# A change to a kernel

A Trainium2 kernel in raw Bass. Each change is traced through the code before it is run; then its result is given, and at the end why.

## The kernel

This version passes the check below.

~~~python
from contextlib import ExitStack
import concourse.bass as bass
from concourse import mybir
F32 = mybir.dt.float32
BF16 = mybir.dt.bfloat16
I32 = mybir.dt.int32
ALU = mybir.AluOpType
ACT = mybir.ActivationFunctionType
AX = mybir.AxisListType
P = 128
BLOCKS = 4
CHAINS = 2
PER = BLOCKS // CHAINS
RING = 20
HALF = RING // 2
GROUP = 4
AHEAD = 4
PINNED = 1.0e30
def gru(nc: bass.Bass, item_seq, emb, W, U, b_i, b_r, Wout, bout, out):
    BATCH, STEPS = item_seq.shape
    ITEMS, D = emb.shape
    GATES = W.shape[1]
    CLASSES = Wout.shape[1]
    COLS = PER * P
    assert D == P and GATES == 3 * D and BATCH == BLOCKS * P and STEPS % RING == 0
    TURNS = STEPS // RING
    TILES = ITEMS // P
    REST = ITEMS - TILES * P
    GROUPS = TILES // GROUP
    assert TILES == GROUPS * GROUP + 1 and 0 < REST < P and GROUPS % AHEAD == 0
    table = nc.dram_tensor("table", [ITEMS + 1, GATES], F32, kind="Internal").ap()
    table_tiles = table[0:TILES * P, :].rearrange("(p j) n -> p j n", j=TILES)
    emb_tiles = emb[0:TILES * P, :].rearrange("(p j) d -> p j d", j=TILES)
    with ExitStack() as ctx:
        def sb(name, shape, dt=F32):
            return ctx.enter_context(nc.sbuf_tensor(name, shape, dt))
        def sem(name):
            return ctx.enter_context(nc.semaphore(name))
        def per_chain(name):
            return [sem(f"{name}{c}") for c in range(CHAINS)]
        raw = sb("raw", [P, RING, BLOCKS, D])
        ring = sb("ring", [P, RING, BLOCKS, GATES])
        emb_in = [ring[:, q, :, :].rearrange("p a b -> p (a b)")[:, 0:GROUP * D] for q in range(AHEAD)]
        emb_t = [ring[:, AHEAD + q, :, :].rearrange("p a b -> p (a b)")[:, 0:GROUP * D] for q in range(2)]
        proj = [ring[:, AHEAD + 2 + q, :, :] for q in range(2)]
        seq = sb("seq", [P, BLOCKS, STEPS], I32)
        row_f = sb("row_f", [P, BLOCKS, STEPS])
        pad_f = sb("pad_f", [P, BLOCKS, STEPS])
        row_raw = sb("row_raw", [P, RING, BLOCKS], I32)
        row_table = sb("row_table", [P, STEPS, BLOCKS], I32)
        row_now = sb("row_now", [P, 2, HALF * BLOCKS], I32)
        pin = sb("pin", [P, RING, BLOCKS], BF16)
        pad_row = sb("pad_row", [1, GATES])
        ident = sb("ident", [P, P])
        ident_bf = sb("ident_bf", [P, P], BF16)
        W_sb = sb("W_sb", [P, GATES])
        U_sb = sb("U_sb", [P, GATES])
        Wout_sb = sb("Wout_sb", [P, CLASSES])
        bout_sb = sb("bout_sb", [P, CLASSES])
        bi = sb("bi", [P, 3])
        br = sb("br", [P, 3])
        b_gates = sb("b_gates", [P, 2])
        b_keep = sb("b_keep", [P, 1])
        h = [sb(f"h{c}", [P, COLS]) for c in range(CHAINS)]
        x_t = [sb(f"x_t{c}", [P, COLS]) for c in range(CHAINS)]
        r = [sb(f"r{c}", [P, COLS]) for c in range(CHAINS)]
        z = [sb(f"z{c}", [P, COLS]) for c in range(CHAINS)]
        one_z = [sb(f"one_z{c}", [P, COLS]) for c in range(CHAINS)]
        rh = [sb(f"rh{c}", [P, COLS]) for c in range(CHAINS)]
        pre = [sb(f"pre{c}", [P, COLS]) for c in range(CHAINS)]
        cand = [sb(f"cand{c}", [P, COLS]) for c in range(CHAINS)]
        zh = [sb(f"zh{c}", [P, COLS]) for c in range(CHAINS)]
        zc = [sb(f"zc{c}", [P, COLS]) for c in range(CHAINS)]
        logits = sb("logits", [P, BLOCKS, CLASSES])
        probs = sb("probs", [P, BLOCKS, CLASSES])
        top = sb("top", [P, BLOCKS])
        neg_top = sb("neg_top", [P, BLOCKS])
        total = sb("total", [P, BLOCKS])
        inv_total = sb("inv_total", [P, BLOCKS])
        bank = [ctx.enter_context(nc.psum_tensor(f"bank{i}", [P, 512], F32)) for i in range(8)]
        reset_bank = [bank[2], bank[5]]
        update_bank = [bank[3], bank[6]]
        cand_bank = [bank[4], bank[7]]
        x_bank = bank[0:2]
        emb_bank = bank[0:2]
        proj_bank = bank[2:6]
        s_seq = sem("seq_loaded")
        s_w = sem("weights_loaded")
        s_const = sem("constants_ready")
        s_ident0 = sem("ident_zeroed")
        s_ident = sem("ident_ready")
        s_idx = sem("index_steps")
        s_raw_rows = sem("raw_rows_ready")
        s_table_rows = sem("table_rows_ready")
        s_bias = sem("biases_ready")
        s_emb = [sem(f"emb_loaded{q}") for q in range(AHEAD)]
        s_embt = sem("emb_transposed")
        s_embc = sem("emb_t_copied")
        s_proj = sem("projected")
        s_pact = sem("proj_copied_scalar")
        s_pdve = sem("proj_copied_vector")
        s_store = [sem(f"table_stored{q}") for q in range(2)]
        s_padrow = sem("pad_row_stored")
        s_now = [sem(f"rows_staged{q}") for q in range(2)]
        s_slot = [per_chain(f"slot{s}_gathered") for s in range(RING)]
        s_free = per_chain("slots_free")
        s_paced = sem("gathers_paced")
        s_xt = per_chain("x_transposed")
        s_xc = per_chain("x_t_copied")
        s_reset = per_chain("reset_summed")
        s_update = per_chain("update_summed")
        s_cand = per_chain("cand_summed")
        s_r = per_chain("r_ready")
        s_z = per_chain("z_ready")
        s_zz = per_chain("one_z_ready")
        s_rh = per_chain("rh_ready")
        s_pre = per_chain("pre_ready")
        s_tanh = per_chain("cand_ready")
        s_zc = per_chain("zc_ready")
        s_h = per_chain("h_ready")
        s_logit_ps = sem("logits_summed")
        s_logit = sem("logits_ready")
        s_top = sem("top_ready")
        s_ntop = sem("neg_top_ready")
        s_exp = sem("exp_ready")
        s_inv = sem("inv_ready")
        s_prob = sem("probs_ready")
        s_out = sem("out_stored")
        block = ctx.enter_context(nc.Block())
        def over_groups(eng, batch):
            batch(0)
            with eng.Fori(1, GROUPS // AHEAD - 1) as n:
                batch(n * AHEAD)
            batch(GROUPS - AHEAD)
        @block.sync
        def _(sp):
            sp.dma_start(seq[:, :, :], item_seq.rearrange("(k p) t -> p k t", p=P)).then_inc(s_seq, 16)
            def load_emb(g, q):
                sp.dma_start(emb_in[q].rearrange("p (j d) -> p j d", d=D),
                             emb_tiles[:, bass.ds(g * GROUP, GROUP), :]).then_inc(s_emb[q], 16)
            load_emb(0, 0)
            sp.dma_start(W_sb[:, :], W).then_inc(s_w, 16)
            for q in range(1, AHEAD):
                load_emb(q, q)
            sp.dma_start(U_sb[:, :], U).then_inc(s_w, 16)
            sp.dma_start(bi[:, :], b_i).then_inc(s_w, 16)
            sp.dma_start(br[:, :], b_r).then_inc(s_w, 16)
            sp.dma_start(Wout_sb[:, :], Wout).then_inc(s_w, 16)
            sp.dma_start(bout_sb[:, :], bout.partition_broadcast(P)).then_inc(s_w, 16)
            sp.wait_ge(s_const, 1)
            sp.dma_start(table[ITEMS:ITEMS + 1, :], pad_row[:, :]).then_inc(s_padrow, 16)
            def store(g, p):
                sp.wait_ge(s_pact, (g + 1) * (GROUP // 2))
                sp.wait_ge(s_pdve, (g + 1) * (GROUP // 2))
                sp.dma_start(table_tiles[:, bass.ds(g * GROUP, GROUP), :], proj[p]).then_inc(s_store[p], 16)
            def batch(g):
                for q in range(AHEAD):
                    sp.wait_ge(s_embt, g + q + 1)
                    if not isinstance(g, int) or g + q + AHEAD < GROUPS:
                        load_emb(g + q + AHEAD, q)
                    elif g + q + AHEAD == GROUPS:
                        sp.dma_start(emb_in[0][:, 0:D], emb_tiles[:, TILES - 1, :]).then_inc(s_emb[0], 16)
                        sp.dma_start(emb_in[0][0:REST, D:2 * D], emb[TILES * P:ITEMS, :]).then_inc(s_emb[0], 16)
                    store(g + q, q % 2)
            over_groups(sp, batch)
            sp.wait_ge(s_pact, GROUPS * (GROUP // 2) + 1)
            sp.dma_start(table_tiles[:, TILES - 1, :], proj[0][:, 0, :]).then_inc(s_store[0], 16)
            sp.wait_ge(s_pdve, GROUPS * (GROUP // 2) + 1)
            sp.dma_start(table[TILES * P:ITEMS, :], proj[0][0:REST, 1, :]).then_inc(s_store[0], 16)
            def stage_rows(turn, q):
                sp.dma_start(row_now[:, q, :],
                             row_table[:, :, :].rearrange("p t k -> p (t k)")[
                                 :, bass.ds((turn * RING + q * HALF) * BLOCKS, HALF * BLOCKS)]
                             ).then_inc(s_now[q], 16)
            sp.wait_ge(s_table_rows, 1)
            stage_rows(1, 0)
            stage_rows(1, 1)
            with sp.Fori(2, TURNS) as turn:
                for q in range(2):
                    for s in range(q * HALF, (q + 1) * HALF):
                        for c in range(CHAINS):
                            sp.wait_ge(s_slot[s][c], turn * (16 * PER))
                    stage_rows(turn, q)
            sp.wait_ge(s_prob, BLOCKS)
            sp.dma_start(out.rearrange("(k p) n -> p k n", p=P), probs[:, :, :]).then_inc(s_out, 16)
            sp.wait_ge(s_out, 16)
        @block.gpsimd
        def _(pool):
            pool.memset(ident[:, :], 0.0).then_inc(s_ident0, 1)
            pool.wait_ge(s_ident0, 1)
            pool.affine_select(out=ident[:, :], in_=ident[:, :], compare_op=ALU.not_equal, fill=1.0,
                               base=0, pattern=[[-1, P]], channel_multiplier=1).then_inc(s_ident, 1)
            def gather(s, k, dst, src, rows):
                pool.indirect_dma_start(dst, None, src, bass.IndirectOffsetOnAxis(rows, 0)
                                        ).then_inc(s_slot[s][k // PER], 16)
            pool.wait_ge(s_raw_rows, 1)
            for s in range(RING):
                for k in range(BLOCKS):
                    gather(s, k, raw[:, s, k, :], emb, row_raw[:, s, k:k + 1])
            pool.wait_ge(s_store[0], 16 * (GROUPS // 2 + 2))
            pool.wait_ge(s_store[1], 16 * (GROUPS // 2))
            pool.wait_ge(s_padrow, 16)
            for s in range(RING):
                for c in range(CHAINS):
                    pool.wait_ge(s_slot[s][c], 16 * PER)
            with pool.Fori(1, TURNS) as turn:
                for s in range(RING):
                    if s % HALF == 0:
                        pool.wait_ge(s_now[s // HALF], turn * 16)
                    for c in range(CHAINS):
                        pool.wait_ge(s_free[c], (turn - 1) * RING + s + 1)
                        pool.sem_inc(s_paced, 1)
                        for k in range(c * PER, (c + 1) * PER):
                            i = (s % HALF) * BLOCKS + k
                            gather(s, k, ring[:, s, k, :], table, row_now[:, s // HALF, i:i + 1])
        @block.tensor
        def _(pe):
            def transpose_group(g, q, tiles=GROUP):
                if tiles == GROUP:
                    pe.wait_ge(s_emb[q], (g - q) * (16 // AHEAD) + 16)
                else:
                    pe.wait_ge(s_emb[q], 16 * (GROUPS // AHEAD + 2))
                if not isinstance(g, int) or g >= 2:
                    pe.wait_ge(s_embc, g - 1)
                for j in range(tiles):
                    n = P if tiles == GROUP or j == 0 else REST
                    last = pe.matmul(emb_bank[q % 2][:, j * P:j * P + n], emb_in[q][0:n, j * D:(j + 1) * D],
                                     ident[0:n, 0:n], start=(j == 0), stop=True, is_transpose=True,
                                     skip_group_check=True)
                last.then_inc(s_embt, 1)
            def project_group(g, p, tiles=GROUP):
                pe.wait_ge(s_embc, g + 1)
                for j in range(tiles):
                    n = P if tiles == GROUP or j == 0 else REST
                    if not isinstance(g, int) or g >= 1:
                        pe.wait_ge((s_pact, s_pdve)[j % 2], (g - 1) * (GROUP // 2) + j // 2 + 1)
                    pe.matmul(proj_bank[j][0:n, 0:GATES], emb_t[p][:, j * P:j * P + n], W_sb[:, :],
                              start=True, stop=True).then_inc(s_proj, 1)
            pe.wait_ge(s_ident, 1)
            transpose_group(0, 0)
            pe.wait_ge(s_w, 16 * 6)
            def batch(g):
                for q in range(AHEAD):
                    if isinstance(g, int) and g + q + 1 == GROUPS:
                        transpose_group(GROUPS, 0, 2)
                    else:
                        transpose_group(g + q + 1, (q + 1) % AHEAD)
                    project_group(g + q, q % 2)
            over_groups(pe, batch)
            project_group(GROUPS, 0, 2)
            def transpose_x(t, c):
                pe.wait_ge(s_slot[t][c], 16 * PER)
                for b in range(PER):
                    last = pe.matmul(x_bank[c][:, b * P:(b + 1) * P], raw[:, t, c * PER + b, :],
                                     ident[:, :], start=(b == 0), stop=True, is_transpose=True,
                                     skip_group_check=True)
                last.then_inc(s_xt[c], 1)
            def wait_banks(t, c):
                pe.wait_ge(s_zz[c], t)
                pe.wait_ge(s_pre[c], t)
            def project_x(t, c):
                pe.wait_ge(s_xc[c], t + 1)
                if t > 0:
                    wait_banks(t, c)
                pe.matmul(reset_bank[c][:, 0:COLS], W_sb[:, D:2 * D], x_t[c][:, :], start=True,
                          stop=False, skip_group_check=True)
                pe.matmul(cand_bank[c][:, COLS:2 * COLS], W_sb[:, 2 * D:3 * D], x_t[c][:, :],
                          start=True, stop=False, skip_group_check=True)
                pe.matmul(update_bank[c][:, 0:COLS], W_sb[:, 0:D], x_t[c][:, :], start=True,
                          stop=False, skip_group_check=True)
                for b in range(PER):
                    k = c * PER + b
                    pe.matmul(update_bank[c][:, b * P:(b + 1) * P], pin[:, t, k:k + 1].broadcast_to([P, P]),
                              ident_bf[:, :], start=False, stop=False, skip_group_check=True)
            def transpose_rows(turn, s, c):
                pe.wait_ge(s_slot[s][c], (turn + 1) * (16 * PER))
                wait_banks(turn * RING + s, c)
                for dst, col, g in ((reset_bank[c], 0, 1), (cand_bank[c], COLS, 2), (update_bank[c], 0, 0)):
                    for b in range(PER):
                        last = pe.matmul(dst[:, col + b * P:col + (b + 1) * P],
                                         ring[:, s, c * PER + b, g * D:(g + 1) * D], ident[:, :],
                                         start=(b == 0), stop=False, is_transpose=True,
                                         skip_group_check=True)
                last.then_inc(s_free[c], 1)
            def recur(t, c):
                pe.wait_ge(s_h[c], t + 1)
                pe.matmul(reset_bank[c][:, 0:COLS], U_sb[:, D:2 * D], h[c][:, :], start=False,
                          stop=True, skip_group_check=True).then_inc(s_reset[c], 1)
                pe.matmul(cand_bank[c][:, 0:COLS], U_sb[:, 2 * D:3 * D], h[c][:, :], start=False,
                          stop=True, skip_group_check=True).then_inc(s_cand[c], 1)
                pe.matmul(update_bank[c][:, 0:COLS], U_sb[:, 0:D], h[c][:, :], start=False,
                          stop=True, skip_group_check=True).then_inc(s_update[c], 1)
            pe.wait_ge(s_pact, GROUPS * (GROUP // 2) + 1)
            pe.wait_ge(s_pdve, GROUPS * (GROUP // 2) + 1)
            pe.wait_ge(s_bias, 1)
            for c in range(CHAINS):
                transpose_x(0, c)
            for t in range(RING):
                for c in range(CHAINS):
                    project_x(t, c)
                    recur(t, c)
                    if t + 1 < RING:
                        transpose_x(t + 1, c)
            with pe.Fori(1, TURNS) as turn:
                for s in range(RING):
                    for c in range(CHAINS):
                        transpose_rows(turn, s, c)
                        recur(turn * RING + s, c)
            for k in range(BLOCKS):
                c, b = k // PER, k % PER
                if b == 0:
                    pe.wait_ge(s_h[c], STEPS + 1)
                last = pe.matmul(bank[0][:, k * CLASSES:(k + 1) * CLASSES], h[c][:, b * P:(b + 1) * P],
                                 Wout_sb[:, :], start=(k == 0), stop=True, skip_group_check=True)
            last.then_inc(s_logit_ps, 1)
        @block.scalar
        def _(act):
            def copy_proj(g, p, j):
                act.wait_ge(s_proj, g * GROUP + j + 1)
                if not isinstance(g, int) or g >= 2:
                    act.wait_ge(s_store[p], (g - p) * 8)
                act.copy(proj[p][:, j, :], proj_bank[j][:, 0:GATES]).then_inc(s_pact, 1)
            def batch(g):
                for q in range(AHEAD):
                    for j in range(0, GROUP, 2):
                        copy_proj(g + q, q % 2, j)
            over_groups(act, batch)
            copy_proj(GROUPS, 0, 0)
            def copy_x(t, c):
                act.wait_ge(s_xt[c], t + 1)
                act.copy(x_t[c][:, :], x_bank[c][:, 0:COLS]).then_inc(s_xc[c], 1)
            def gates(t, c):
                act.wait_ge(s_reset[c], t + 1)
                act.activation(r[c][:, :], reset_bank[c][:, 0:COLS], ACT.Sigmoid,
                               bias=b_gates[:, 1:2]).then_inc(s_r[c], 1)
                act.wait_ge(s_update[c], t + 1)
                act.activation(z[c][:, :], update_bank[c][:, 0:COLS], ACT.Sigmoid,
                               bias=b_gates[:, 0:1]).then_inc(s_z[c], 1)
                act.activation(one_z[c][:, :], update_bank[c][:, 0:COLS], ACT.Sigmoid,
                               bias=b_keep[:, 0:1], scale=-1.0).then_inc(s_zz[c], 1)
            def candidate(t, c):
                act.wait_ge(s_pre[c], t + 1)
                act.activation(cand[c][:, :], pre[c][:, :], ACT.Tanh, bias=bi[:, 2:3]).then_inc(s_tanh[c], 1)
            act.wait_ge(s_bias, 1)
            for c in range(CHAINS):
                copy_x(0, c)
            for t in range(RING):
                for c in range(CHAINS):
                    gates(t, c)
                    if t + 1 < RING:
                        copy_x(t + 1, c)
                    candidate(t, c)
            with act.Fori(1, TURNS) as turn:
                for s in range(RING):
                    for c in range(CHAINS):
                        gates(turn * RING + s, c)
                        candidate(turn * RING + s, c)
            act.wait_ge(s_ntop, 1)
            for k in range(BLOCKS):
                act.activation(probs[:, k, :], logits[:, k, :], ACT.Exp, bias=neg_top[:, k:k + 1],
                               accum_out=total[:, k:k + 1]).then_inc(s_exp, 1)
        @block.vector
        def _(dve):
            dve.memset(pad_row[:, :], 0.0).then_inc(s_idx, 1)
            for c in range(CHAINS):
                dve.memset(h[c][:, :], 0.0).then_inc(s_h[c], 1)
                dve.sem_inc(s_free[c], RING)
            dve.wait_ge(s_idx, 1)
            dve.memset(pad_row[:, 0:D], PINNED).then_inc(s_const, 1)
            dve.wait_ge(s_seq, 16)
            dve.tensor_scalar(row_f[:, :, :], seq[:, :, :], 0.0, float(ITEMS), ALU.is_lt, ALU.mult).then_inc(s_idx, 1)
            dve.wait_ge(s_idx, 2)
            dve.tensor_tensor(row_f[:, :, :], row_f[:, :, :], seq[:, :, :], ALU.add).then_inc(s_idx, 1)
            dve.wait_ge(s_idx, 3)
            dve.tensor_scalar(row_f[:, :, :], row_f[:, :, :], 0.0, float(ITEMS - 1), ALU.max, ALU.min).then_inc(s_idx, 1)
            dve.wait_ge(s_idx, 4)
            dve.tensor_copy(row_raw[:, :, :], row_f[:, :, 0:RING].rearrange("p k t -> p t k")).then_inc(s_raw_rows, 1)
            dve.tensor_scalar(pad_f[:, :, :], seq[:, :, :], 0.0, float(ITEMS), ALU.is_equal, ALU.mult).then_inc(s_idx, 1)
            dve.wait_ge(s_idx, 5)
            dve.tensor_tensor(row_table[:, :, :], row_f[:, :, :].rearrange("p k t -> p t k"),
                              pad_f[:, :, :].rearrange("p k t -> p t k"), ALU.add).then_inc(s_table_rows, 1)
            dve.tensor_scalar(pin[:, :, :], pad_f[:, :, 0:RING].rearrange("p k t -> p t k"), PINNED / ITEMS,
                              None, ALU.mult)
            dve.wait_ge(s_w, 16 * 6)
            dve.tensor_tensor(b_gates[:, :], bi[:, 0:2], br[:, 0:2], ALU.add).then_inc(s_idx, 1)
            dve.wait_ge(s_idx, 6)
            dve.tensor_scalar(b_keep[:, :], b_gates[:, 0:1], -1.0, None, ALU.mult)
            dve.wait_ge(s_ident, 1)
            dve.tensor_copy(ident_bf[:, :], ident[:, :]).then_inc(s_bias, 1)
            def copy_emb(g, p, cols=GROUP * P):
                dve.wait_ge(s_embt, g + 1)
                if not isinstance(g, int) or g >= 2:
                    dve.wait_ge(s_proj, (g - 1) * GROUP)
                dve.tensor_copy(emb_t[p][:, 0:cols], emb_bank[p][:, 0:cols]).then_inc(s_embc, 1)
            def copy_proj(g, p, j, n=P):
                dve.wait_ge(s_proj, g * GROUP + j + 1)
                if not isinstance(g, int) or g >= 2:
                    dve.wait_ge(s_store[p], (g - p) * 8)
                dve.tensor_copy(proj[p][0:n, j, :], proj_bank[j][0:n, 0:GATES]).then_inc(s_pdve, 1)
            copy_emb(0, 0)
            def batch(g):
                for q in range(AHEAD):
                    if isinstance(g, int) and g + q + 1 == GROUPS:
                        copy_emb(GROUPS, 0, P + REST)
                    else:
                        copy_emb(g + q + 1, (q + 1) % 2)
                    for j in range(1, GROUP, 2):
                        copy_proj(g + q, q % 2, j)
            over_groups(dve, batch)
            copy_proj(GROUPS, 0, 1, REST)
            def reset_h(t, c):
                dve.wait_ge(s_cand[c], t + 1)
                dve.wait_ge(s_r[c], t + 1)
                dve.scalar_tensor_tensor(out=rh[c][:, :], in0=cand_bank[c][:, 0:COLS],
                                         scalar=br[:, 2:3], in1=r[c][:, :], op0=ALU.add,
                                         op1=ALU.mult).then_inc(s_rh[c], 1)
            def add_x(t, c):
                dve.wait_ge(s_rh[c], t + 1)
                dve.tensor_tensor(pre[c][:, :], rh[c][:, :], cand_bank[c][:, COLS:2 * COLS],
                                  ALU.add).then_inc(s_pre[c], 1)
            def kept(t, c):
                dve.wait_ge(s_z[c], t + 1)
                dve.tensor_tensor(zh[c][:, :], z[c][:, :], h[c][:, :], ALU.mult)
            def added(t, c):
                dve.wait_ge(s_tanh[c], t + 1)
                dve.tensor_tensor(zc[c][:, :], one_z[c][:, :], cand[c][:, :], ALU.mult).then_inc(s_zc[c], 1)
            def new_h(t, c):
                dve.wait_ge(s_zc[c], t + 1)
                dve.tensor_tensor(h[c][:, :], zh[c][:, :], zc[c][:, :], ALU.add).then_inc(s_h[c], 1)
            def half_step(t, c, t_other):
                if t_other is not None:
                    added(t_other, 1 - c)
                reset_h(t, c)
                if t_other is not None:
                    new_h(t_other, 1 - c)
                add_x(t, c)
                kept(t, c)
            for t in range(RING):
                half_step(t, 0, t - 1 if t else None)
                half_step(t, 1, t)
            with dve.Fori(1, TURNS) as turn:
                for s in range(RING):
                    t = turn * RING + s
                    half_step(t, 0, t - 1)
                    half_step(t, 1, t)
            added(STEPS - 1, 1)
            new_h(STEPS - 1, 1)
            dve.wait_ge(s_logit_ps, 1)
            for k in range(BLOCKS):
                dve.tensor_tensor(logits[:, k, :], bank[0][:, k * CLASSES:(k + 1) * CLASSES],
                                  bout_sb[:, :], ALU.add).then_inc(s_logit, 1)
            dve.wait_ge(s_logit, BLOCKS)
            dve.tensor_reduce(top[:, :], logits[:, :, :], AX.X, ALU.max).then_inc(s_top, 1)
            dve.wait_ge(s_top, 1)
            dve.tensor_scalar(neg_top[:, :], top[:, :], -1.0, None, ALU.mult).then_inc(s_ntop, 1)
            dve.wait_ge(s_exp, BLOCKS)
            dve.reciprocal(inv_total[:, :], total[:, :]).then_inc(s_inv, 1)
            dve.wait_ge(s_inv, 1)
            for k in range(BLOCKS):
                dve.tensor_scalar(probs[:, k, :], probs[:, k, :], inv_total[:, k:k + 1], None,
                                  ALU.mult).then_inc(s_prob, 1)
_INS = ["r_item_seq", "L0_rec_emb", "L0_rec_W", "L0_rec_U", "L0_rec_b_i", "L0_rec_b_r", "L0_rec_Wout", "L0_rec_bout"]
def kernel(**inputs):
    import numpy as np
    import concourse.bacc as bacc
    from concourse.bass_utils import run_bass_kernel_spmd as run
    nc = bacc.Bacc("TRN2", target_bir_lowering=False, num_devices=1)
    arrays, args = {}, []
    for name in _INS:
        a = np.asarray(inputs[name])
        if name in ("L0_rec_b_i", "L0_rec_b_r"):
            a = a.reshape(3, -1).T
        a = np.ascontiguousarray(a)
        arrays[f"in_{name}"] = a
        args.append(nc.dram_tensor(f"in_{name}", a.shape, mybir.dt.from_np(a.dtype), kind="ExternalInput").ap())
    shape = (inputs["r_item_seq"].shape[0], inputs["L0_rec_Wout"].shape[1])
    out = nc.dram_tensor("out_probs", shape, F32, kind="ExternalOutput").ap()
    gru(nc, *args, out)
    return run(nc, [arrays], core_ids=[0]).results[0]["out_probs"]
~~~

## The check

Each version is built for the chip and then run in the instruction-level simulator with its race detector on. The run must end, and the outputs must be finite and agree with the reference within bounds. A version can fail by a data race, a semaphore race, a deadlock, NaN or inf, wrong values, a read of memory that it has not written, or a refusal by the build. The simulator fills memory that was never written with NaN and refuses most reads of bytes that still belong to an earlier tile.

## Change 1, to the kernel above

~~~diff
--- before.py
+++ after.py
@@ -2,7 +2,6 @@
 import concourse.bass as bass
 from concourse import mybir
 F32 = mybir.dt.float32
-BF16 = mybir.dt.bfloat16
 I32 = mybir.dt.int32
 ALU = mybir.AluOpType
 ACT = mybir.ActivationFunctionType
@@ -11,7 +10,7 @@
 BLOCKS = 4
 CHAINS = 2
 PER = BLOCKS // CHAINS
-RING = 20
+RING = 8
 HALF = RING // 2
 GROUP = 4
 AHEAD = 4
@@ -38,21 +37,17 @@
             return ctx.enter_context(nc.semaphore(name))
         def per_chain(name):
             return [sem(f"{name}{c}") for c in range(CHAINS)]
-        raw = sb("raw", [P, RING, BLOCKS, D])
+        emb_in = [sb(f"emb_in{q}", [P, GROUP * D]) for q in range(AHEAD)]
+        emb_t = [sb(f"emb_t{p}", [P, GROUP * D]) for p in range(2)]
+        proj = [sb(f"proj{p}", [P, GROUP, GATES]) for p in range(2)]
         ring = sb("ring", [P, RING, BLOCKS, GATES])
-        emb_in = [ring[:, q, :, :].rearrange("p a b -> p (a b)")[:, 0:GROUP * D] for q in range(AHEAD)]
-        emb_t = [ring[:, AHEAD + q, :, :].rearrange("p a b -> p (a b)")[:, 0:GROUP * D] for q in range(2)]
-        proj = [ring[:, AHEAD + 2 + q, :, :] for q in range(2)]
         seq = sb("seq", [P, BLOCKS, STEPS], I32)
         row_f = sb("row_f", [P, BLOCKS, STEPS])
         pad_f = sb("pad_f", [P, BLOCKS, STEPS])
-        row_raw = sb("row_raw", [P, RING, BLOCKS], I32)
         row_table = sb("row_table", [P, STEPS, BLOCKS], I32)
         row_now = sb("row_now", [P, 2, HALF * BLOCKS], I32)
-        pin = sb("pin", [P, RING, BLOCKS], BF16)
         pad_row = sb("pad_row", [1, GATES])
         ident = sb("ident", [P, P])
-        ident_bf = sb("ident_bf", [P, P], BF16)
         W_sb = sb("W_sb", [P, GATES])
         U_sb = sb("U_sb", [P, GATES])
         Wout_sb = sb("Wout_sb", [P, CLASSES])
@@ -62,7 +57,6 @@
         b_gates = sb("b_gates", [P, 2])
         b_keep = sb("b_keep", [P, 1])
         h = [sb(f"h{c}", [P, COLS]) for c in range(CHAINS)]
-        x_t = [sb(f"x_t{c}", [P, COLS]) for c in range(CHAINS)]
         r = [sb(f"r{c}", [P, COLS]) for c in range(CHAINS)]
         z = [sb(f"z{c}", [P, COLS]) for c in range(CHAINS)]
         one_z = [sb(f"one_z{c}", [P, COLS]) for c in range(CHAINS)]
@@ -78,19 +72,18 @@
         total = sb("total", [P, BLOCKS])
         inv_total = sb("inv_total", [P, BLOCKS])
         bank = [ctx.enter_context(nc.psum_tensor(f"bank{i}", [P, 512], F32)) for i in range(8)]
-        reset_bank = [bank[2], bank[5]]
-        update_bank = [bank[3], bank[6]]
-        cand_bank = [bank[4], bank[7]]
-        x_bank = bank[0:2]
+        reset_bank = [[bank[0], bank[1]], [bank[4], bank[5]]]
+        update_bank = [bank[2], bank[6]]
+        cand_bank = [bank[3], bank[7]]
         emb_bank = bank[0:2]
         proj_bank = bank[2:6]
         s_seq = sem("seq_loaded")
-        s_w = sem("weights_loaded")
+        s_w = sem("W_loaded")
+        s_params = sem("parameters_loaded")
         s_const = sem("constants_ready")
         s_ident0 = sem("ident_zeroed")
         s_ident = sem("ident_ready")
         s_idx = sem("index_steps")
-        s_raw_rows = sem("raw_rows_ready")
         s_table_rows = sem("table_rows_ready")
         s_bias = sem("biases_ready")
         s_emb = [sem(f"emb_loaded{q}") for q in range(AHEAD)]
@@ -105,9 +98,7 @@
         s_slot = [per_chain(f"slot{s}_gathered") for s in range(RING)]
         s_free = per_chain("slots_free")
         s_paced = sem("gathers_paced")
-        s_xt = per_chain("x_transposed")
-        s_xc = per_chain("x_t_copied")
-        s_reset = per_chain("reset_summed")
+        s_reset = [[sem(f"reset_summed{c}{b}") for b in range(PER)] for c in range(CHAINS)]
         s_update = per_chain("update_summed")
         s_cand = per_chain("cand_summed")
         s_r = per_chain("r_ready")
@@ -127,6 +118,12 @@
         s_prob = sem("probs_ready")
         s_out = sem("out_stored")
         block = ctx.enter_context(nc.Block())
+        def over_turns(eng, one_turn):
+            one_turn(0)
+            with eng.Fori(1, TURNS) as turn:
+                one_turn(turn)
+        def positive(x):
+            return not isinstance(x, int) or x > 0
         def over_groups(eng, batch):
             batch(0)
             with eng.Fori(1, GROUPS // AHEAD - 1) as n:
@@ -134,25 +131,22 @@
             batch(GROUPS - AHEAD)
         @block.sync
         def _(sp):
-            sp.dma_start(seq[:, :, :], item_seq.rearrange("(k p) t -> p k t", p=P)).then_inc(s_seq, 16)
             def load_emb(g, q):
-                sp.dma_start(emb_in[q].rearrange("p (j d) -> p j d", d=D),
+                sp.dma_start(emb_in[q][:, :].rearrange("p (j d) -> p j d", d=D),
                              emb_tiles[:, bass.ds(g * GROUP, GROUP), :]).then_inc(s_emb[q], 16)
             load_emb(0, 0)
             sp.dma_start(W_sb[:, :], W).then_inc(s_w, 16)
             for q in range(1, AHEAD):
                 load_emb(q, q)
-            sp.dma_start(U_sb[:, :], U).then_inc(s_w, 16)
-            sp.dma_start(bi[:, :], b_i).then_inc(s_w, 16)
-            sp.dma_start(br[:, :], b_r).then_inc(s_w, 16)
-            sp.dma_start(Wout_sb[:, :], Wout).then_inc(s_w, 16)
-            sp.dma_start(bout_sb[:, :], bout.partition_broadcast(P)).then_inc(s_w, 16)
+            sp.dma_start(seq[:, :, :], item_seq.rearrange("(k p) t -> p k t", p=P)).then_inc(s_seq, 16)
+            for dst, src in ((U_sb, U), (bi, b_i), (br, b_r), (Wout_sb, Wout), (bout_sb, bout.partition_broadcast(P))):
+                sp.dma_start(dst[:, :], src).then_inc(s_params, 16)
             sp.wait_ge(s_const, 1)
             sp.dma_start(table[ITEMS:ITEMS + 1, :], pad_row[:, :]).then_inc(s_padrow, 16)
             def store(g, p):
                 sp.wait_ge(s_pact, (g + 1) * (GROUP // 2))
                 sp.wait_ge(s_pdve, (g + 1) * (GROUP // 2))
-                sp.dma_start(table_tiles[:, bass.ds(g * GROUP, GROUP), :], proj[p]).then_inc(s_store[p], 16)
+                sp.dma_start(table_tiles[:, bass.ds(g * GROUP, GROUP), :], proj[p][:, :, :]).then_inc(s_store[p], 16)
             def batch(g):
                 for q in range(AHEAD):
                     sp.wait_ge(s_embt, g + q + 1)
@@ -173,9 +167,9 @@
                                  :, bass.ds((turn * RING + q * HALF) * BLOCKS, HALF * BLOCKS)]
                              ).then_inc(s_now[q], 16)
             sp.wait_ge(s_table_rows, 1)
-            stage_rows(1, 0)
-            stage_rows(1, 1)
-            with sp.Fori(2, TURNS) as turn:
+            stage_rows(0, 0)
+            stage_rows(0, 1)
+            with sp.Fori(1, TURNS) as turn:
                 for q in range(2):
                     for s in range(q * HALF, (q + 1) * HALF):
                         for c in range(CHAINS):
@@ -193,26 +187,21 @@
             def gather(s, k, dst, src, rows):
                 pool.indirect_dma_start(dst, None, src, bass.IndirectOffsetOnAxis(rows, 0)
                                         ).then_inc(s_slot[s][k // PER], 16)
-            pool.wait_ge(s_raw_rows, 1)
-            for s in range(RING):
-                for k in range(BLOCKS):
-                    gather(s, k, raw[:, s, k, :], emb, row_raw[:, s, k:k + 1])
             pool.wait_ge(s_store[0], 16 * (GROUPS // 2 + 2))
             pool.wait_ge(s_store[1], 16 * (GROUPS // 2))
             pool.wait_ge(s_padrow, 16)
-            for s in range(RING):
-                for c in range(CHAINS):
-                    pool.wait_ge(s_slot[s][c], 16 * PER)
-            with pool.Fori(1, TURNS) as turn:
+            def one_turn(turn):
                 for s in range(RING):
                     if s % HALF == 0:
-                        pool.wait_ge(s_now[s // HALF], turn * 16)
+                        pool.wait_ge(s_now[s // HALF], turn * 16 + 16)
                     for c in range(CHAINS):
-                        pool.wait_ge(s_free[c], (turn - 1) * RING + s + 1)
+                        if positive(turn):
+                            pool.wait_ge(s_free[c], (turn - 1) * RING + s + 1)
                         pool.sem_inc(s_paced, 1)
                         for k in range(c * PER, (c + 1) * PER):
                             i = (s % HALF) * BLOCKS + k
                             gather(s, k, ring[:, s, k, :], table, row_now[:, s // HALF, i:i + 1])
+            over_turns(pool, one_turn)
         @block.tensor
         def _(pe):
             def transpose_group(g, q, tiles=GROUP):
@@ -238,7 +227,7 @@
                               start=True, stop=True).then_inc(s_proj, 1)
             pe.wait_ge(s_ident, 1)
             transpose_group(0, 0)
-            pe.wait_ge(s_w, 16 * 6)
+            pe.wait_ge(s_w, 16)
             def batch(g):
                 for q in range(AHEAD):
                     if isinstance(g, int) and g + q + 1 == GROUPS:
@@ -248,69 +237,44 @@
                     project_group(g + q, q % 2)
             over_groups(pe, batch)
             project_group(GROUPS, 0, 2)
-            def transpose_x(t, c):
-                pe.wait_ge(s_slot[t][c], 16 * PER)
+            def transpose_rows(turn, s, c):
+                t = turn * RING + s
+                pe.wait_ge(s_slot[s][c], (turn + 1) * (16 * PER))
+                if positive(t):
+                    pe.wait_ge(s_zz[c], t)
+                    pe.wait_ge(s_pre[c], t)
+                reset, update, cands = reset_bank[c], update_bank[c], cand_bank[c]
                 for b in range(PER):
-                    last = pe.matmul(x_bank[c][:, b * P:(b + 1) * P], raw[:, t, c * PER + b, :],
-                                     ident[:, :], start=(b == 0), stop=True, is_transpose=True,
-                                     skip_group_check=True)
-                last.then_inc(s_xt[c], 1)
-            def wait_banks(t, c):
-                pe.wait_ge(s_zz[c], t)
-                pe.wait_ge(s_pre[c], t)
-            def project_x(t, c):
-                pe.wait_ge(s_xc[c], t + 1)
-                if t > 0:
-                    wait_banks(t, c)
-                pe.matmul(reset_bank[c][:, 0:COLS], W_sb[:, D:2 * D], x_t[c][:, :], start=True,
-                          stop=False, skip_group_check=True)
-                pe.matmul(cand_bank[c][:, COLS:2 * COLS], W_sb[:, 2 * D:3 * D], x_t[c][:, :],
-                          start=True, stop=False, skip_group_check=True)
-                pe.matmul(update_bank[c][:, 0:COLS], W_sb[:, 0:D], x_t[c][:, :], start=True,
-                          stop=False, skip_group_check=True)
-                for b in range(PER):
-                    k = c * PER + b
-                    pe.matmul(update_bank[c][:, b * P:(b + 1) * P], pin[:, t, k:k + 1].broadcast_to([P, P]),
-                              ident_bf[:, :], start=False, stop=False, skip_group_check=True)
-            def transpose_rows(turn, s, c):
-                pe.wait_ge(s_slot[s][c], (turn + 1) * (16 * PER))
-                wait_banks(turn * RING + s, c)
-                for dst, col, g in ((reset_bank[c], 0, 1), (cand_bank[c], COLS, 2), (update_bank[c], 0, 0)):
-                    for b in range(PER):
-                        last = pe.matmul(dst[:, col + b * P:col + (b + 1) * P],
-                                         ring[:, s, c * PER + b, g * D:(g + 1) * D], ident[:, :],
-                                         start=(b == 0), stop=False, is_transpose=True,
+                    for dst, g, start in ((reset[b][:, 0:P], 1, True),
+                                          (cands[:, COLS + b * P:COLS + (b + 1) * P], 2, b == 0),
+                                          (update[:, b * P:(b + 1) * P], 0, b == 0)):
+                        last = pe.matmul(dst, ring[:, s, c * PER + b, g * D:(g + 1) * D], ident[:, :],
+                                         start=start, stop=False, is_transpose=True,
                                          skip_group_check=True)
                 last.then_inc(s_free[c], 1)
             def recur(t, c):
                 pe.wait_ge(s_h[c], t + 1)
-                pe.matmul(reset_bank[c][:, 0:COLS], U_sb[:, D:2 * D], h[c][:, :], start=False,
-                          stop=True, skip_group_check=True).then_inc(s_reset[c], 1)
+                for b in range(PER):
+                    pe.matmul(reset_bank[c][b][:, 0:P], U_sb[:, D:2 * D], h[c][:, b * P:(b + 1) * P],
+                              start=False, stop=True, skip_group_check=True).then_inc(s_reset[c][b], 1)
                 pe.matmul(cand_bank[c][:, 0:COLS], U_sb[:, 2 * D:3 * D], h[c][:, :], start=False,
                           stop=True, skip_group_check=True).then_inc(s_cand[c], 1)
                 pe.matmul(update_bank[c][:, 0:COLS], U_sb[:, 0:D], h[c][:, :], start=False,
                           stop=True, skip_group_check=True).then_inc(s_update[c], 1)
             pe.wait_ge(s_pact, GROUPS * (GROUP // 2) + 1)
             pe.wait_ge(s_pdve, GROUPS * (GROUP // 2) + 1)
-            pe.wait_ge(s_bias, 1)
-            for c in range(CHAINS):
-                transpose_x(0, c)
-            for t in range(RING):
-                for c in range(CHAINS):
-                    project_x(t, c)
-                    recur(t, c)
-                    if t + 1 < RING:
-                        transpose_x(t + 1, c)
-            with pe.Fori(1, TURNS) as turn:
+            pe.wait_ge(s_params, 16 * 5)
+            def one_turn(turn):
                 for s in range(RING):
                     for c in range(CHAINS):
                         transpose_rows(turn, s, c)
                         recur(turn * RING + s, c)
+            over_turns(pe, one_turn)
             for k in range(BLOCKS):
                 c, b = k // PER, k % PER
                 if b == 0:
                     pe.wait_ge(s_h[c], STEPS + 1)
-                last = pe.matmul(bank[0][:, k * CLASSES:(k + 1) * CLASSES], h[c][:, b * P:(b + 1) * P],
+                last = pe.matmul(bank[7][:, k * CLASSES:(k + 1) * CLASSES], h[c][:, b * P:(b + 1) * P],
                                  Wout_sb[:, :], start=(k == 0), stop=True, skip_group_check=True)
             last.then_inc(s_logit_ps, 1)
         @block.scalar
@@ -326,13 +290,12 @@
                         copy_proj(g + q, q % 2, j)
             over_groups(act, batch)
             copy_proj(GROUPS, 0, 0)
-            def copy_x(t, c):
-                act.wait_ge(s_xt[c], t + 1)
-                act.copy(x_t[c][:, :], x_bank[c][:, 0:COLS]).then_inc(s_xc[c], 1)
             def gates(t, c):
-                act.wait_ge(s_reset[c], t + 1)
-                act.activation(r[c][:, :], reset_bank[c][:, 0:COLS], ACT.Sigmoid,
-                               bias=b_gates[:, 1:2]).then_inc(s_r[c], 1)
+                for b in range(PER):
+                    act.wait_ge(s_reset[c][b], t + 1)
+                    last = act.activation(r[c][:, b * P:(b + 1) * P], reset_bank[c][b][:, 0:P],
+                                          ACT.Sigmoid, bias=b_gates[:, 1:2])
+                last.then_inc(s_r[c], 1)
                 act.wait_ge(s_update[c], t + 1)
                 act.activation(z[c][:, :], update_bank[c][:, 0:COLS], ACT.Sigmoid,
                                bias=b_gates[:, 0:1]).then_inc(s_z[c], 1)
@@ -342,19 +305,12 @@
                 act.wait_ge(s_pre[c], t + 1)
                 act.activation(cand[c][:, :], pre[c][:, :], ACT.Tanh, bias=bi[:, 2:3]).then_inc(s_tanh[c], 1)
             act.wait_ge(s_bias, 1)
-            for c in range(CHAINS):
-                copy_x(0, c)
-            for t in range(RING):
-                for c in range(CHAINS):
-                    gates(t, c)
-                    if t + 1 < RING:
-                        copy_x(t + 1, c)
-                    candidate(t, c)
-            with act.Fori(1, TURNS) as turn:
+            def one_turn(turn):
                 for s in range(RING):
                     for c in range(CHAINS):
                         gates(turn * RING + s, c)
                         candidate(turn * RING + s, c)
+            over_turns(act, one_turn)
             act.wait_ge(s_ntop, 1)
             for k in range(BLOCKS):
                 act.activation(probs[:, k, :], logits[:, k, :], ACT.Exp, bias=neg_top[:, k:k + 1],
@@ -364,7 +320,6 @@
             dve.memset(pad_row[:, :], 0.0).then_inc(s_idx, 1)
             for c in range(CHAINS):
                 dve.memset(h[c][:, :], 0.0).then_inc(s_h[c], 1)
-                dve.sem_inc(s_free[c], RING)
             dve.wait_ge(s_idx, 1)
             dve.memset(pad_row[:, 0:D], PINNED).then_inc(s_const, 1)
             dve.wait_ge(s_seq, 16)
@@ -374,19 +329,14 @@
             dve.wait_ge(s_idx, 3)
             dve.tensor_scalar(row_f[:, :, :], row_f[:, :, :], 0.0, float(ITEMS - 1), ALU.max, ALU.min).then_inc(s_idx, 1)
             dve.wait_ge(s_idx, 4)
-            dve.tensor_copy(row_raw[:, :, :], row_f[:, :, 0:RING].rearrange("p k t -> p t k")).then_inc(s_raw_rows, 1)
             dve.tensor_scalar(pad_f[:, :, :], seq[:, :, :], 0.0, float(ITEMS), ALU.is_equal, ALU.mult).then_inc(s_idx, 1)
             dve.wait_ge(s_idx, 5)
             dve.tensor_tensor(row_table[:, :, :], row_f[:, :, :].rearrange("p k t -> p t k"),
                               pad_f[:, :, :].rearrange("p k t -> p t k"), ALU.add).then_inc(s_table_rows, 1)
-            dve.tensor_scalar(pin[:, :, :], pad_f[:, :, 0:RING].rearrange("p k t -> p t k"), PINNED / ITEMS,
-                              None, ALU.mult)
-            dve.wait_ge(s_w, 16 * 6)
+            dve.wait_ge(s_params, 16 * 5)
             dve.tensor_tensor(b_gates[:, :], bi[:, 0:2], br[:, 0:2], ALU.add).then_inc(s_idx, 1)
             dve.wait_ge(s_idx, 6)
-            dve.tensor_scalar(b_keep[:, :], b_gates[:, 0:1], -1.0, None, ALU.mult)
-            dve.wait_ge(s_ident, 1)
-            dve.tensor_copy(ident_bf[:, :], ident[:, :]).then_inc(s_bias, 1)
+            dve.tensor_scalar(b_keep[:, :], b_gates[:, 0:1], -1.0, None, ALU.mult).then_inc(s_bias, 1)
             def copy_emb(g, p, cols=GROUP * P):
                 dve.wait_ge(s_embt, g + 1)
                 if not isinstance(g, int) or g >= 2:
@@ -435,19 +385,17 @@
                     new_h(t_other, 1 - c)
                 add_x(t, c)
                 kept(t, c)
-            for t in range(RING):
-                half_step(t, 0, t - 1 if t else None)
-                half_step(t, 1, t)
-            with dve.Fori(1, TURNS) as turn:
+            def one_turn(turn):
                 for s in range(RING):
                     t = turn * RING + s
-                    half_step(t, 0, t - 1)
+                    half_step(t, 0, t - 1 if positive(t) else None)
                     half_step(t, 1, t)
+            over_turns(dve, one_turn)
             added(STEPS - 1, 1)
             new_h(STEPS - 1, 1)
             dve.wait_ge(s_logit_ps, 1)
             for k in range(BLOCKS):
-                dve.tensor_tensor(logits[:, k, :], bank[0][:, k * CLASSES:(k + 1) * CLASSES],
+                dve.tensor_tensor(logits[:, k, :], bank[7][:, k * CLASSES:(k + 1) * CLASSES],
                                   bout_sb[:, :], ALU.add).then_inc(s_logit, 1)
             dve.wait_ge(s_logit, BLOCKS)
             dve.tensor_reduce(top[:, :], logits[:, :, :], AX.X, ALU.max).then_inc(s_top, 1)
~~~

### Trace

1. Hunks in order.
- `BF16` dropped; `RING` 20 to 8, so `HALF` = 4 and `s_slot` has 16 semaphores.
- `raw`, `row_raw`, `pin`, `ident_bf`, `x_t` removed; `emb_in`, `emb_t`, `proj` become tensors of their own.
- Banks: `reset_bank` [[0,1],[4,5]], `update_bank` [2,6], `cand_bank` [3,7].
- `s_w` split into `s_w` and `s_params`; `s_reset` per block; `s_raw_rows`, `s_xt`, `s_xc` removed.
- `over_turns` and `positive` added.
- SP: loads reordered; rows staged from turn 0, loop `Fori(1, TURNS)`.
- Pool: raw gathers removed; `s_now` wait `turn * 16 + 16`; `s_free` wait skipped in turn 0.
- PE: `transpose_rows` and `recur` use per-block reset banks; logits go to `bank[7]`.
- ACT: `copy_x` removed; two reset sigmoids.
- DVE: `sem_inc(s_free[c], RING)` removed; `s_bias` moves to the `b_keep` write; logits read from `bank[7]`.

2. Shape and space. `assert ... STEPS % RING == 0` now needs STEPS divisible by 8. The value of STEPS is left out; the passing code gives only divisibility by 20. Space falls: `ring` goes from 20·4·384·4 = 122880 to 49152 bytes, `raw` frees 40960, and the new tensors add 8192 + 4096 + 12288 = 24576. `proj[p]` keeps the shape [P, 4, GATES].

3. Parameter semaphores. `s_w` has one DMA, so `pe.wait_ge(s_w, 16)` means `W_sb` has landed. `s_params` has five DMAs, and PE and DVE both wait for the full 80. PE's wait precedes its reads of `U_sb` and `Wout_sb`; DVE's precedes `bi`, `br`, `bout_sb`. ACT reads `bi`, `b_gates`, `b_keep` after `s_bias` 1, posted by the `b_keep` write itself, which follows `wait_ge(s_idx, 6)`. The `s_idx` count is unchanged: memset 1, three `row_f` steps to 4, `pad_f` 5, `b_gates` 6. PE's dropped `s_bias` wait guarded `pin` and `ident_bf`, both gone; `pe.wait_ge(s_ident, 1)` still guards `ident`.

4. Row staging. Can SP overwrite `row_now[:, q]` while gathers read it? Turn 0 is staged, `s_now[q]` = 16, Pool waits 0·16+16. SP at turn 1 waits `s_slot[s][c]` ≥ 1·32 for the four slots of half q, which is both turn 0 gathers of each slot and chain. Turn 1 gathers cannot add to that count, since Pool needs `s_now` ≥ 32 first, and that comes from this staging. At turn 3 SP waits 96, `s_now` reaches 64, Pool waits 64. The last turn stages TURNS−1 with `s_now` = 16·TURNS, equal to Pool's wait; the slice ends at STEPS·BLOCKS. One staging DMA per semaphore is in flight at a time.

5. Ring slots. `s_free[c]` now starts at 0 and step t leaves it at t+1. Pool at turn 1, s = 0 waits for 1, the transposes of step 0, which read slot 0. At turn 2, s = 7 it waits 16, step 15, slot 7 of turn 1. The increment sits on the last of six matmuls, and the Trainium skill, "TensorE: Matmul & The Clock Gate", states that matmuls finish in program order. Turn 0 writes a `ring` that nothing aliases any longer, and with the raw gathers gone the removed `s_slot` waits have nothing to guard. PE waits `s_slot` ≥ (turn+1)·32, and the next turn's gathers of that slot need the `s_free` that follows this wait. The table reads follow the unchanged `s_store` and `s_padrow` waits. `s_paced` gains turn 0 increments and has no waiter.

6. Handover of banks from the table phase. Step 0 has no `s_zz` or `s_pre` wait. Banks 2 to 5: PE waits `s_pact` and `s_pdve` ≥ 2·GROUPS+1, every projection copy. Banks 0 and 1, now reset banks: the last `copy_emb(GROUPS, 0, P + REST)` posts `s_embc` = GROUPS+1, which `project_group(GROUPS, 0, 2)` waits for. Banks 6 and 7 are unused earlier.

7. Accumulation bits, one step of chain 0. Order: bank 0 start, bank 3 columns 256:384 start, bank 2 columns 0:128 start, then bank 1 start, bank 3 columns 384:512 and bank 2 columns 128:256 without start. The Trainium skill, "PSUM — Partial Sum Buffer", states that a first matmul clears the bits of the whole bank, that a later one overwrites where the bit is clear, and that an fp32 transpose sets its bits. So the b = 1 transposes overwrite. In `recur`, the reset matmuls add in banks 0 and 1 at 0:128, the update matmul adds at 0:256, and the candidate matmul overwrites columns 0:256, whose bits are clear. Each bank gets one start per step. Padding in turn 0 comes from table row ITEMS: `row_f` 0 plus `pad_f` ITEMS, with `PINNED` in gate 0.

8. Reset banks in steady state. ACT waits `s_reset[c][b]` ≥ t+1 and reads bank b while PE may write the other bank; they are different banks. PE rewrites both at step t+1 after `s_pre[c]` ≥ t+1. That follows `s_rh`, which follows `s_r`. The b = 0 sigmoid carries no increment. Does `s_r` on the b = 1 sigmoid cover it, both its PSUM read and its write of `r[c][:, 0:128]`? The same PSUM page states that ScalarE's queue is strict FIFO, and the increment is attached to an engine instruction behind it. The two write disjoint columns and neither reads the other's output. The write of `r` at t+1 follows DVE's read at t through `s_pre`, PE's wait, and `s_reset`.

9. Logits in `bank[7]`, which is `cand_bank[1]`. The k = 0 matmul writes it with start after only `pe.wait_ge(s_h[0], STEPS + 1)`. Can DVE still be reading bank 7? The last reads are `reset_h(T,1)` and `add_x(T,1)`, T = STEPS−1. `half_step(T, 1, T)` runs `added(T,0)`, `reset_h(T,1)`, `new_h(T,0)`, `add_x(T,1)`. `s_h[0]` reaches STEPS+1 at `new_h(T,0)`. `add_x(T,1)` comes after it and reads `cand_bank[1][:, COLS:2 * COLS]`.

10. What else could order those two? PE waits `s_pre[1]` only to T, in `transpose_rows` of step T; `add_x(T,1)` posts T+1. The wait on `s_h[1]` ≥ STEPS+1 comes at k = 2, after the k = 0 and k = 1 writes. So those two matmuls and `add_x(T,1)` are both released by `new_h(T,0)` and are unordered, in one bank on all 128 partitions. CLASSES is left out; 4·CLASSES ≤ 512 keeps k = 0, 1 within columns 0:256, so the bytes are disjoint from 256:512. The cited PSUM page warns that a TensorE write and a VectorE read in one bank and quadrant collide even at disjoint columns. The old `bank[0]` had no reader after turn 0.

11. Deadlock. PE step 0 needs Pool's turn 0 gathers, which need stores and staging from SP, none of which need recurrence results. `s_h`, `s_zz`, `s_pre` counts match `t` from 0.

12. Weighing. The counts, slot reuse and accumulation close. Two risks remain. The assert on STEPS would come first but rests on a value left out. The bank 7 conflict has no ordering on any schedule and both accesses are released by the same instruction; the doubt is whether disjoint columns are reported. The forecast is a PSUM bank conflict at the logits matmul.

Verdict before the run: it fails with a data race (chance of passing: 22 in 100).

### Result

The version failed with a data race.

~~~text
PsumBankConflict: PSUM bank conflict (core 0): PE WRITE(bank7) and the earlier DVE READ(bank7) both use PSUM bank 7, partitions 0-31, and nothing orders them: the earlier instruction is DVE instruction #2082 and engine PE is only synchronized with DVE instructions through #2081.
Prior Instruction I-2239 : DVE TensorTensor wait:S[rh_ready1]>=R[DVE_tmp_2220] out=[dt.float32@pre1_set:[[256, 128], [1, 256]]] in=[dt.float32@rh1_set:[[256, 128], [1, 256]], dt.float32@bank7_set+256:[[512, 128], [1, 256]]] op=AluOpType.add  update:S[pre_ready1]++1
Current Instruction I-1255 :  PE Matmult wait:S[h_ready0]>=201 out=[dt.float32@bank7_set:[[512, 128], [1, 100]]] in=[dt.float32@Wout_sb_set:[[100, 128], [1, 100]], dt.float32@h0_set:[[256, 128], [1, 128]]] start_tensor_calc=True stop_tensor_calc=True tile_size=(128, 128) tile_position=(0, 0) 
~~~

## Trying a fix

Steps 9 and 10 found it: I-1255 is the `k = 0` logits matmul, released by `h_ready0` at 201, and I-2239 is `add_x(T,1)`, DVE #2082, one past #2081. The repair returns logits to `bank[0]`, whose last reader, chain 0's sigmoid, precedes that release.

~~~diff
--- before.py
+++ after.py
@@ -275,5 +275,5 @@
                 if b == 0:
                     pe.wait_ge(s_h[c], STEPS + 1)
-                last = pe.matmul(bank[7][:, k * CLASSES:(k + 1) * CLASSES], h[c][:, b * P:(b + 1) * P],
+                last = pe.matmul(bank[0][:, k * CLASSES:(k + 1) * CLASSES], h[c][:, b * P:(b + 1) * P],
                                  Wout_sb[:, :], start=(k == 0), stop=True, skip_group_check=True)
             last.then_inc(s_logit_ps, 1)
@@ -396,5 +396,5 @@
             dve.wait_ge(s_logit_ps, 1)
             for k in range(BLOCKS):
-                dve.tensor_tensor(logits[:, k, :], bank[7][:, k * CLASSES:(k + 1) * CLASSES],
+                dve.tensor_tensor(logits[:, k, :], bank[0][:, k * CLASSES:(k + 1) * CLASSES],
                                   bout_sb[:, :], ALU.add).then_inc(s_logit, 1)
             dve.wait_ge(s_logit, BLOCKS)
~~~

Bank 0 is read last by `gates(T, 0)`; `s_r[0]`, `reset_h(T, 0)` and `new_h(T, 0)` follow it before `s_h[0]` reaches 201. Chain 1 uses banks 4 to 7, so nothing unordered remains in bank 0. Four outputs of 100 columns fill 400 of 512, and the first clears the bits. The one doubt is the `b = 0` sigmoid, which has no increment, but the same pattern held in every earlier step. Wrong values hidden behind the stop are a small risk. Chance of passing: 93 in 100.

The patched version passed the check.

The pass confirms that logits in `bank[0]` are ordered for the check; no chip ran the patched version. The patch cures the fault and adds no wait. It gives up the change's placement of the logits in `bank[7]`. Keeping that placement with `pe.wait_ge(s_pre[1], STEPS)` before the logits loop is another place to mend, which no run tested. The two hunks belong together, and neither was run alone.

## Why change 1 failed

The deciding rule is in the Trainium skill, "PSUM — Partial Sum Buffer": two engines in one bank and quadrant must be ordered, whatever the columns. By that page an overlap on a chip raises `PSUM_COLLISION` and can give the reader wrong data (not run). In the original kernel the wait on `s_h[0]` sufficed because the last read of `bank[0]` before the logits was by `copy_x`, before the `Fori` turns.

The trace in hindsight. Steps 9 and 10 decided it and named the reported pair. Step 10's "both released by `new_h(T,0)`" and step 12's "released by the same instruction" are false: the message shows `add_x` waiting on `rh_ready1`, posted by `reset_h(T,1)`; it follows `new_h` in queue order. Step 10's "no reader after turn 0" omits the logits add, which reads `bank[0]` behind `s_logit_ps`. Steps 2 and 10 rested on left-out values: the message puts STEPS at 200 (25·8, so the assert holds) and CLASSES at 100, so k = 0, 1 write columns 0:200. The failing run settles that disjoint columns of one bank are reported. Step 8 rested on ScalarE queue order, as does the patched version's use of `bank[0]`; the pass does not settle it for a chip.

To carry over. When a final matmul is moved to another PSUM bank, find the last earlier VectorE access and the last earlier ScalarE access to that bank in the quadrants that the matmul writes, at any columns, and check that the matmul is ordered after both. With two interleaved chains, a wait on one chain's last result need not cover the other chain's banks.
